# A change to a kernel

A Trainium2 kernel in raw Bass. Each change is traced through the code before it is run; then its result is given, and at the end why.

## The inputs

From the reference program:

~~~python
kernel_name = 'mk_xattn_ffn_d4_seqx_r4_92bfa8'
~~~

The reference program's inputs, by name, type and shape:

~~~text
x: float32 [16, 128, 256]
ctx_1024: float32 [16, 128, 256]
mask_1x1xSxS2_bk0: bool [1, 1, 128, 128]
L0_xattn_Wq: float32 [256, 256]
L0_xattn_bq: float32 [256]
L0_xattn_Wk: float32 [256, 256]
L0_xattn_bk: float32 [256]
L0_xattn_Wv: float32 [256, 256]
L0_xattn_bv: float32 [256]
L0_xattn_Wo: float32 [256, 256]
L0_xattn_bo: float32 [256]
L0_ffn_clip_x: float32 [1]
L0_ffn_clip_down: float32 [1]
L0_ffn_w_gate: float32 [704, 256]
L0_ffn_w_up: float32 [704, 256]
L0_ffn_w_down: float32 [256, 704]
L1_xattn_Wq: float32 [256, 256]
L1_xattn_bq: float32 [256]
L1_xattn_Wk: float32 [256, 256]
L1_xattn_bk: float32 [256]
L1_xattn_Wv: float32 [256, 256]
L1_xattn_bv: float32 [256]
L1_xattn_Wo: float32 [256, 256]
L1_xattn_bo: float32 [256]
L1_ffn_w1: float32 [1024, 256]
L1_ffn_b1: float32 [1024]
L1_ffn_w2: float32 [256, 1024]
L1_ffn_b2: float32 [256]
L2_xattn_Wq: float32 [256, 256]
L2_xattn_bq: float32 [256]
L2_xattn_Wk: float32 [256, 256]
L2_xattn_bk: float32 [256]
L2_xattn_Wv: float32 [256, 256]
L2_xattn_bv: float32 [256]
L2_xattn_Wo: float32 [256, 256]
L2_xattn_bo: float32 [256]
L2_ffn_wi: float32 [1024, 256]
L2_ffn_bi: float32 [1024]
L2_ffn_wo: float32 [256, 1024]
L2_ffn_bo: float32 [256]
L2_ffn_lora_A: float32 [8, 16, 256]
L2_ffn_lora_B: float32 [8, 1024, 16]
L2_ffn_gate_w: float32 [8, 256]
L2_ffn_gate_b: float32 [8]
L3_xattn_q_w: float32 [256, 256]
L3_xattn_k_w: float32 [256, 256]
L3_xattn_norm_w: float32 [256]
L3_xattn_gate_w: float32 [256, 256]
L3_xattn_gate_b: float32 [256]
L3_ffn_Wq: float32 [4, 256, 256]
L3_ffn_bq: float32 [4, 256]
L3_ffn_Wk: float32 [4, 256, 256]
L3_ffn_bk: float32 [4, 256]
L3_ffn_Wv: float32 [4, 256, 256]
L3_ffn_bv: float32 [4, 256]
L3_ffn_Wg1: float32 [256, 128]
L3_ffn_bg1: float32 [128]
L3_ffn_Wg2: float32 [128, 4]
L3_ffn_bg2: float32 [4]
L3_ffn_Wo: float32 [256, 256]
L3_ffn_bo: float32 [256]
~~~

## The kernel

This version passes the check below. Parts that the changes do not touch are left out, as marked.

~~~python
# ... lines 1 to 4 stand in the diff
BF16 = mybir.dt.bfloat16
U8 = mybir.dt.uint8
I32 = mybir.dt.int32
ALU = mybir.AluOpType
ACT = mybir.ActivationFunctionType
AX = mybir.AxisListType
P = 128
NB = 16
D = 256
DC = D // P
# ... lines 15 to 19 left out
NS = 2
TURNS = NB // NS
BANK = 512
# ... lines 23 to 25 left out
HIDDEN = 2.0 ** 100
KEEP = int(P * 0.9)
# ... lines 28 to 35 stand in the diff
        return self.ctx.enter_context(self.nc.sbuf_tensor(f"{self.name}_{name}", shape, dt))
    def ps(self, name, shape, dt=F32):
        return self.ctx.enter_context(self.nc.psum_tensor(f"{self.name}_{name}", shape, dt))
    def sem(self, name):
        s = self.nc.alloc_semaphore(f"{self.name}_{name}")
        self.sems.append(s)
        return s
# ... lines 43 to 52 stand in the diff
def arrived(eng, g, *groups):
# ... lines 54 to 59 left out
class Turned:
    def __init__(self, sec, banks, lots):
        self.banks, self.lots = banks, lots
        self.ps, self.sb = sec.sem("turned_ps"), sec.sem("turned_sb")
    def tensor(self, pe, ident):
        for n, (sources, _) in enumerate(self.lots):
            if n >= 2:
                pe.wait_ge(self.sb, n - 1)
            for m, src in enumerate(sources):
                rows, cols = src.shape[0], src.shape[1]
                mm = pe.transpose(self.banks[n % 2][0:cols, m * P:m * P + rows], src, ident[0:rows, 0:rows])
            mm.then_inc(self.ps, 1)
    def scalar(self, act):
        for n, (sources, dst) in enumerate(self.lots):
            act.wait_ge(self.ps, n + 1)
            rows = sources[0].shape[0]
            ps = self.banks[n % 2][:, :].rearrange("p (m r) -> p m r", r=P)
            act.copy(dst, ps[:, 0:len(sources), 0:rows]).then_inc(self.sb, 1)
# ... lines 78 to 84 left out
class LayerNorm:
    def __init__(self, sec, g, kept=None):
        self.g = g
        self.std, self.t1, self.t2 = sec.sb("ln_std", [P, NB]), sec.sb("ln_t1", [P, NB]), sec.sb("ln_t2", [P, NB])
        self.r0, self.rstd = sec.sb("ln_r0", [P, NB]), sec.sb("ln_rstd", [P, NB, 1])
        self.mv = sec.sb("ln_mv", [P, NB, 2])
        if kept:
# ... lines 92 to 98 stand in the diff
            dve.wait_ge(self.s_step, 4 * n + k)
        var, r0, t1, t2 = self.mv[:, lo:hi, 1], self.r0[:, lo:hi], self.t1[:, lo:hi], self.t2[:, lo:hi]
        for b in range(lo, hi):
            ins = dve.bn_aggr(self.mv[:, b, :], self.g.stats[:, b, :])
        ins.then_inc(self.s_aggr, 1)
# ... lines 104 to 109 left out
    def scalar_part(self, act, n, lo, hi):
        act.wait_ge(self.s_aggr, n + 1)
# ... lines 112 to 117 left out
    def vector_norm(self, dve, s, b):
        dve.tensor_scalar(self.xn[s][:, :], self.g.x[:, b, :], self.mv[:, b, 0:1], self.rstd[:, b, :],
                          ALU.subtract, ALU.mult).then_inc(self.s_xn[s], 1)
class Rsqrt:
    STEPS = 12
    def __init__(self, sec, name, width):
        self.v, self.t, self.y = (sec.sb(f"{name}_{n}", [P, width]) for n in ("v", "t", "y"))
        self.u = sec.sb(f"{name}_u", [P, width])
        self.j = sec.sb(f"{name}_j", [P, width], I32)
        self.s = sec.sem(f"{name}_step")
# ... lines 128 to 141 left out
class RsqrtPool:
    def __init__(self, sec, name, width, y=None):
        self.v, self.h, self.t = (sec.sb(f"{name}_{n}", [P, width]) for n in ("v", "h", "t"))
        self.y = sec.sb(f"{name}_y", [P, width])[:, :] if y is None else y
        self.u, self.c = sec.sb(f"{name}_u", [P, width]), sec.sb(f"{name}_c", [P, width])
        self.j = sec.sb(f"{name}_j", [P, width], I32)
        self.s_v, self.s_j, self.s_y = sec.sem(f"{name}_v"), sec.sem(f"{name}_j"), sec.sem(f"{name}_guess")
        self.s = sec.sem(f"{name}_newton")
# ... lines 150 to 170 left out
    def __init__(self, first, v):
        self.first, self.v = first, v
        self.pair = bass.ds(first, NS)
# ... lines 174 to 197 left out
    sec = Section(nc, "setup")
    with sec:
        ctx_nat = sec.sb("ctx_nat", [P, NB, D])
        banks = banks_of(sec)
# ... lines 202 to 274 left out
class Seq:
    def __init__(self, b, s, v, nth, earlier):
        self.b, self.s, self.v, self.nth, self.earlier = b, s, v, nth, earlier
class FixedStep:
    def __init__(self, b, count):
        self.b, self.count = b, count
    def at(self, k):
        b = self.b + k
        if not 0 <= b < self.count:
            return None
        return Seq(b, b % 2, b // 2 + 1, lambda t: NQ * (b // 2) + 1 + t, lambda n: self.at(k - n))
class LoopStep:
    def __init__(self, eng, i, odd, known):
        self.eng, self.i, self.odd, self.known = eng, i, odd, known
# ... lines 289 to 294 left out
    def at(self, k):
        n = self.odd + k
        half = n // 2
        return Seq(2 * self.i + n, n % 2, self.snap(1, half + 1), lambda t: self.snap(NQ, NQ * half + 1 + t),
                   lambda m: self.at(k - m))
def sweep(eng, step, ahead=2, behind=2, count=NB):
# ... lines 301 to 308 left out
    for b in range(last, count + behind):
        step(FixedStep(b, count))
# ... lines 311 to 326 stand in the diff
        sbs = lambda nm, shape, dt=F32: [sec.sb(f"{nm}{s}", shape, dt) for s in range(2)]
# ... lines 328 to 340 left out
        s_set = sec.sem("padding_set")
        if turned:
            s_w_ps, s_w = ({k: sec.sem(f"{n}_{k}") for k in turned} for n in ("turned_ps", "turned"))
# ... lines 344 to 350 left out
        if pruned:
# ... lines 352 to 359 left out
            CS, KT = F[:, 0:P], G[:, 0:P]
            val, s_val, padded = vp, s_vp, vp
        else:
# ... lines 363 to 369 stand in the diff
                return w
            m = mix[s]
            q = {n: m[:, at:at + DC * D].rearrange("p (c n) -> p c n", c=DC) for n, at in g.mixed_at.items()
                 if n[0] == "W"}
            at = g.mixed_at
# ... lines 375 to 378 left out
        def at_step(st, b):
            return kind == MIXED and isinstance(st, FixedStep) and st.b == b
# ... lines 381 to 388 left out
        with sec.block() as block:
            @block.sync
            def _(sp):
# ... lines 392 to 400 left out
                elif later:
                    share = max(3, -(-len(later) // NB))
# ... lines 403 to 407 left out
            def _(pool):
# ... lines 409 to 417 left out
                def step(st):
# ... lines 419 to 434 left out
                    if new:
                        pool.wait_ge(ln.s_xn[new.s], new.v)
                        pool.tensor_tensor(g.x[:, new.b, :], g.x[:, new.b, :], w["bo"], ALU.add
                                           ).then_inc(s_bo[new.s], 1)
                sweep(pool, step)
            @block.tensor
            def _(pe):
                arrived(pe, g, *needs)
                def turn_x(q):
# ... lines 444 to 450 stand in the diff
                        pe.wait_ge(s_xT[nearer.s], nearer.v)
                    turn_x_into(F, q.s)
# ... lines 453 to 487 left out
                def scores(q):
# ... lines 489 to 497 left out
                    for c in range(DC):
                        for j in range(NJ):
                            rows = slice(32 * j, 32 * j + 32)
# ... lines 501 to 552 left out
                def step(st):
# ... lines 554 to 571 left out
                        piece(nxt, project_v)
# ... lines 573 to 585 stand in the diff
                        piece(last, project_out)
                        piece(cur, turn_probs, 2)
                        if kind == MIXED and nxt:
                            pe.wait_ge(s_q[nxt.s], nxt.v)
                        if at_step(st, 0):
                            late.tensor_hidden(pe, F[:, D:2 * D])
                        if at_step(st, 1):
                            late.tensor_logits(pe, F[:, D:2 * D])
# ... lines 594 to 601 stand in the diff
                    mm.then_inc(s_w_ps[k], 1)
                def fill():
                    if turned:
# ... lines 605 to 608 left out
                    for s, bank in ((0, T[1]), (1, G)):
                        pe.wait_ge(ln.s_xn[s], 1)
# ... lines 611 to 622 left out
                    if turned:
# ... lines 624 to 630 stand in the diff
            @block.scalar
            def _(act):
                def exp(q, j):
# ... lines 634 to 644 left out
                def copy_x(q):
                    act.wait_ge(s_xT_ps[q.s], q.v)
                    act.copy(xT[q.s][:, :, :], two(F[:, 0:D])).then_inc(s_xT[q.s], 1)
# ... lines 648 to 663 left out
                def share(q, n):
                    if n == 0 and q.earlier(2):
                        act.wait_ge(s_v[q.earlier(2).s], q.earlier(2).v)
                    mixing.share(act, q, n)
# ... lines 668 to 704 left out
            def _(dve):
# ... lines 706 to 766 left out
                def keep_values(q):
# ... lines 768 to 770 left out
                    for c in range(DC):
                        ins = dve.tensor_tensor(vp[s][:, c * NJ:c * NJ + NJ, 0:4:3, :],
# ... lines 773 to 787 left out
                def step(st):
# ... lines 789 to 792 left out
                            work(q, *args)
# ... lines 794 to 799 stand in the diff
                            copied(dve, q, j)
# ... lines 801 to 815 left out
                    else:
                        if not cur:
                            piece(far, norm_x)
                        if at_step(st, -2):
                            late.vector_seeds(dve)
                        if at_step(st, 2):
                            late.vector_shares(dve)
                        piece(cur, least, 0)
# ... lines 824 to 829 stand in the diff
                        if mixed_here(new):
                            mixing.more(dve, new, 0)
                        if at_step(st, 0):
# ... lines 833 to 840 left out
                        if cur:
# ... lines 842 to 849 stand in the diff
                        if cur and (not isinstance(cur.b, int) or cur.b >= 2):
                            beside[0].row_max(dve, g, cur.b - 2)
                    if kind == PRUNED and cur:
                        beside.round(dve, cur.b)
                def fill():
# ... lines 855 to 863 left out
                    dve.wait_ge(s_set, SETS)
# ... lines 865 to 880 left out
def rounded(eng, out, tmp, src, scalar, sem, n, clip=None):
# ... lines 882 to 888 left out
class GlobalMax:
    def __init__(self, sec, name, bank):
        self.ps, self.one = bank, sec.sb(f"{name}_one", [1, 1])
        self.s_row, self.s_one, self.s_all = sec.sem(f"{name}_row"), sec.sem(f"{name}_one"), sec.sem(f"{name}_all")
    def tensor(self, pe, g, col, s_col, n):
        pe.wait_ge(s_col, n)
        pe.transpose(self.ps[0:1, 0:P], col, g.ident[:, :]).then_inc(self.s_row, 1)
        pe.wait_ge(self.s_one, 1)
        pe.matmul(self.ps[:, P:P + 1], g.onesP[0:1, :], self.one[:, :], start=True, stop=True
                  ).then_inc(self.s_all, 1)
# ... lines 899 to 903 left out
class FakeQuantWeights:
    def __init__(self, nc, sb, rows, down):
        self.rows, self.down = rows, down
        self.top, self.scale, self.inv = (sb(f"f0_{n}", [P, 2 * FC0 + DC])[:, :] for n in ("top", "scale", "inverse"))
        self.s_zero, self.s_scale, self.s_inv = (nc.alloc_semaphore(f"f0_{n}") for n in ("padding", "scale", "inverse"))
# ... lines 909 to 927 left out
    def __init__(self, nc, sb, rows):
        self.rows = rows
        self.rounded = sb("f1_rounded", [P, NB, D], BF16)[:, :, :]
        self.sums, self.mean = sb("f1_sums", [P, 2, 2])[:, :, :], sb("f1_mean", [P, 2])[:, :]
        self.inv = sb("f1_inverse", [P, 2, NB // 2])[:, :, :]
        self.junk = sb("f1_junk", [P, NB // 4 * D])[:, :]
        self.s_sum = nc.alloc_semaphore("f1_sums_made")
        self.s_scaled, self.s_clipped = nc.alloc_semaphore("f1_scaled"), nc.alloc_semaphore("f1_clipped")
# ... lines 936 to 947 left out
        row, scale = self.rows[:, k, :], self.inv.rearrange("p w k -> p (w k)")[:, bass.ds(k, 1)]
# ... lines 949 to 954 left out
    sec = Section(nc, "L0f")
    with sec:
        ln = LayerNorm(sec, g)
        banks = [sec.ps(f"bank{n}", [P, BANK]) for n in range(8)]
# ... lines 959 to 1173 left out
    sec = Section(nc, "L1f")
    F = 1024
    FC = F // P
    with sec:
        ln = LayerNorm(sec, g)
        H, T2 = ([[sec.ps(f"{n}{s}_{m}", [P, BANK]) for m in range(2)] for s in range(NS)] for n in (
            "hidden", "h_turned"))
# ... lines 1181 to 1416 left out
    def __init__(self, sec, name, rows, groups, n):
        self.shape = [rows, groups, n]
        self.m, self.f = (sec.sb(f"{name}_{k}", [rows, 2, groups]) for k in ("m", "f"))
        self.c, self.d, self.one = (sec.sb(f"{name}_{k}", [rows, 2, groups, n]) for k in ("c", "d", "one"))
        self.rest = sec.sb(f"{name}_rest", self.shape)
        self.s = sec.sem(f"{name}_step")
# ... lines 1423 to 1440 left out
def lora_ffn(nc, g, w):
    sec = Section(nc, "L2f")
    E, R, F = 8, 16, 1024
    FC = F // P
    with sec:
        ln = LayerNorm(sec, g)
        U = [[sec.ps(f"inner{s}_{t}", [P, BANK]) for t in range(2)] for s in range(NS)]
        X, Y = ([sec.ps(f"{n}{s}", [P, BANK]) for s in range(NS)] for n in ("x_turned", "y_ps"))
# ... lines 1449 to 1453 left out
        lg, dl, diff = sec.sb("logits", [P, NS, E]), sec.sb("dl", [P, NS, E + 1]), sec.sb("diff", [P, NS, E])
        den, rden, vs, warm = (sec.sb(n, [P, k]) for n, k in (("den", NS), ("rden", NS), ("vs", NS), ("warm", 1)))
        tk = TopTwo(sec, "top", P, NS, E)
# ... lines 1457 to 1482 left out
        (s_xT_ps, s_xT, s_xTb, s_t_ps, s_lg, s_ta, s_taT_ps, s_taT, s_first, s_y_ps, s_y, s_x) = (
            sec.per_stream(n) for n in ("xT_ps", "xT", "xTb", "lora_ps", "logits", "masked", "maskedT_ps",
                                        "maskedT", "first_made", "y_ps", "y", "x_done"))
# ... lines 1486 to 1488 left out
        s_dl, s_e, s_vs, s_diff, s_den, s_rden = (sec.sem(n) for n in (
            "shifted", "exp", "val_sum", "mask_diff", "den", "inverse_den"))
        s_bo2 = sec.sem("bo2")
        with sec.block() as block:
# ... lines 1493 to 1617 left out
                pool.tensor_tensor(bo2[:, :], w["bo"], w["bo"], ALU.add).then_inc(s_bo2, 1)
            @block.vector
            def _(dve):
# ... lines 1621 to 1630 left out
                        dve.tensor_tensor(lg[:, s, :], X[s][:, D + P:D + P + E], w["gate_b"], ALU.add
                                          ).then_inc(s_lg[s], 1)
# ... lines 1633 to 1648 left out
                def step(old, cur, nxt):
# ... lines 1650 to 1684 left out
                    if cur:
                        dve.wait_ge(s_e, cur.v)
                        dve.tensor_reduce(den[:, :], dl[:, :, 0:E], AX.X, ALU.add).then_inc(s_den, 1)
                        dve.wait_ge(s_den, cur.v)
                        dve.reciprocal(rden[:, :], den[:, :]).then_inc(s_rden, 1)
# ... lines 1690 to 1694 left out
class Place:
    def __init__(self, nc, sb, name):
        self.nc, self.put, self.name = nc, sb, name
    def sb(self, name, shape, dt=F32):
        return self.put(f"{self.name}_{name}", shape, dt)
    def sem(self, name):
# ... lines 1701 to 1706 stand in the diff
        self.g, self.w, self.lo, self.n, self.groups = g, w, lo, n, n // 4
        self.var, self.mean = g.kept_mv[:, lo:lo + n, 1], g.kept_mv[:, lo:lo + n, 0]
        self.rstd = g.kept_rstd[:, lo:lo + n, 0]
        self.rs = RsqrtPool(at, "rs", n, self.rstd)
        self.share, self.r, self.mr = (at.sb(k, [P, n]) for k in ("token_share", "r", "mr"))
        self.spread_r, self.rows = at.sb("spread_r", [P, n, 32]), at.sb("pooled_rows", [P, D])
        self.corr, self.pooled, self.hid = at.sb("correction", [P, n]), at.sb("pooled", [P, DC, n]), at.sb("hid", [HID, n])
# ... lines 1714 to 1724 stand in the diff
        pool.memset(self.rs.c[:, :], 1.5).then_inc(self.s_set, 1)
# ... lines 1726 to 1823 stand in the diff
        self.g = g
        self.mix = [at.sb(f"mix{s}", [P, g.mixw]) for s in range(2)]
        self.s_share, self.s_mixed = ([[at.sem(f"{nm}{n}_{s}") for s in range(2)] for n in range(2)]
                                      for nm in ("share", "mixed"))
        self.lots = (slice(0, g.mixed_at["Wv"]), slice(g.mixed_at["Wv"], g.mixw))
    def share(self, act, q, n):
        g, lot = self.g, self.lots[n]
        first = act.value_load(g.chosen[0:1, q.b, 0:1], min_val=0, max_val=3)
        act.activation(self.mix[q.s][:, lot], g.experts[:, first, lot], ACT.Copy, scale=g.gates[:, q.b, 0, :]
                       ).then_inc(self.s_share[n][q.s], 1)
    def more(self, dve, q, n):
        g, lot = self.g, self.lots[n]
        second = dve.value_load(g.chosen[0:1, q.b, 1:2], min_val=0, max_val=3)
        dve.wait_ge(self.s_share[n][q.s], q.v)
# ... lines 1838 to 1844 stand in the diff
    with sec:
        ln = LayerNorm(sec, g)
        X, L, H = ([sec.ps(f"{n}{s}", [P, BANK]) for s in range(NS)] for n in ("turned", "logits_ps", "h_tilde"))
        ZG, ZQ = sec.ps("gate_ps", [P, BANK]), sec.ps("query_ps", [P, BANK])
# ... lines 1849 to 1852 left out
        xn, nm, mem = (many(4, n, [P, D]) for n in ("xnorm", "nm", "mem"))
# ... lines 1854 to 1868 left out
        with sec.block() as block:
# ... lines 1870 to 1876 left out
            def _(pe):
# ... lines 1878 to 1885 left out
                def turn(n):
                    pe.wait_ge(s_xn, n + 1)
                    pe.wait_ge(s_nm, n + 1)
                    if n >= 2:
                        pe.wait_ge(s_t, n - 1)
# ... lines 1891 to 1895 left out
                def query(n):
                    pe.wait_ge(s_t, n + 1)
                    if n == 0:
                        pe.wait_ge(s_qk, 1)
                    else:
                        pe.wait_ge(s_q, n)
# ... lines 1902 to 1905 left out
                    mm.then_inc(s_q_ps, 1)
# ... lines 1907 to 1918 stand in the diff
                    mm.then_inc(s_g_ps, 1)
                def logits(n):
                    pe.wait_ge(s_q, n + 1)
                    if n >= 2:
                        pe.wait_ge(s_lg, n - 1)
                        pe.wait_ge(s_pT, n - 1)
# ... lines 1925 to 1930 left out
                def turn_probs(n):
                    pe.wait_ge(s_p, n + 1)
                    if n >= 2:
                        pe.wait_ge(s_pT, n - 1)
# ... lines 1935 to 1937 left out
                def mix(n):
                    pe.wait_ge(s_pT, n + 1)
# ... lines 1940 to 1951 stand in the diff
                def step(n, has):
# ... lines 1953 to 1965 left out
            def _(act):
# ... lines 1967 to 1969 left out
                act.copy(qk[:, :, :], ZG[:, :].rearrange("p (c n) -> p c n", c=DC)).then_inc(s_qk, 1)
                def step(n, has):
# ... lines 1972 to 1975 left out
                    if has(2):
# ... lines 1977 to 1979 left out
                        act.copy(xnT[n % 2][:, :, :, :], X[n % 2][:, :].rearrange("p (n c t) -> p n c t", n=2, c=DC)
                                 ).then_inc(s_t, 1)
                    if has(1):
# ... lines 1983 to 1985 left out
                        act.copy(qT[(n + 1) % 2][:, :, :], two(ZQ[:, 0:D])).then_inc(s_q, 1)
# ... lines 1987 to 2005 stand in the diff
                late.pool_set(pool)
# ... lines 2007 to 2013 stand in the diff
                arrived(dve, g, "L3_xattn")
                ln.vector_start(dve)
                dve.tensor_tensor(ms[:, :], ln.mv[:, :, 1], ln.rstd[:, :, 0], ALU.mult).then_inc(s_ms, 1)
                dve.wait_ge(s_ms, 1)
                dve.tensor_tensor(ms[:, :], ms[:, :], ln.rstd[:, :, 0], ALU.mult).then_inc(s_ms, 1)
                dve.wait_ge(s_ms, 2)
                r = rs.vector(dve, ms[:, :], 1.0, 1e-6, 1)
                def normalise(n):
                    if n >= 4:
                        dve.wait_ge(s_base, n - 3)
                    dve.tensor_scalar(xn[n % 4][:, :], g.x[:, n, :], ln.mv[:, n, 0:1], ln.rstd[:, n, :],
                                      ALU.subtract, ALU.mult).then_inc(s_xn, 1)
                    dve.wait_ge(s_xn, n + 1)
                    dve.scalar_tensor_tensor(out=nm[n % 4][:, :], in0=xn[n % 4][:, :], scalar=r[:, n:n + 1],
                                             in1=w["norm_w"], op0=ALU.mult, op1=ALU.mult).then_inc(s_nm, 1)
                def hide(n):
# ... lines 2030 to 2033 left out
                    dve.tensor_tensor(lgt[k][:, :, :], L[k][:, 0:D].rearrange("p (k t) -> p k t", k=2),
                                      g.causal[:, :, :], ALU.add).then_inc(s_lg, 1)
                    dve.wait_ge(s_lg, n + 1)
                    dve.tensor_reduce(mx[k][:, 0:1], lgt[k][:, :, :], AX.XY, ALU.max).then_inc(s_mx, 1)
                    dve.wait_ge(s_mx, n + 1)
# ... lines 2039 to 2058 stand in the diff
                    dve.wait_ge(s_tz, n + 1)
                    dve.scalar_tensor_tensor(out=d[k][:, :], in0=z[k][:, :], scalar=1.0, in1=d[k][:, :],
# ... lines 2061 to 2068 left out
                    dve.bn_stats(g.stats[:, n, :], g.x[:, n, :])
# ... lines 2070 to 2075 stand in the diff
                    if has(3):
                        normalise(n + 3)
                    if has(-1):
# ... lines 2079 to 2094 stand in the diff
        s_out = sec.sem("out")
        with sec.block() as block:
# ... lines 2097 to 2100 left out
def program(nc, a, out):
    g = Globals()
    with ExitStack() as whole:
        scope = [whole]
        def sb(name, shape, dt=F32):
            return scope[-1].enter_context(nc.sbuf_tensor(name, shape, dt))
        g.loads, g.counts = [], {"x": 1}
        g.loaded = {"x": nc.alloc_semaphore("x_loaded")}
        def loading(what, dst, src):
            if what not in g.loaded:
                g.loaded[what] = nc.alloc_semaphore(f"{what}_loaded")
                g.counts[what] = 0
            g.counts[what] += 1
            g.loads.append((dst, src, what))
        def load(what, name, shape, src, dt=F32):
            t = sb(name, shape, dt)
            t = t[tuple(slice(None) for _ in shape)]
            loading(what, t, src)
            return t
        def matrix(what, name):
            r, n = a[name].shape
            return load(what, name, [P, r // P, n], a[name].rearrange("(c p) n -> p c n", p=P))
        def column(what, name):
            return load(what, name, [P, a[name].shape[0] // P], a[name].rearrange("(c p) -> p c", p=P))
        def row(what, name):
            return load(what, name, [P, a[name].shape[0]], a[name].partition_broadcast(P))
        g.x = sb("x_all", [P, NB, D])
        g.stats = sb("stats", [P, NB, 6])
        g.ctxT = sb("ctxT_all", [P, NB, DC, P])
        g.ident, g.hmask, g.causal = sb("ident", [P, P]), sb("hmask", [P, HC]), sb("causal", [P, 2, P])
        g.early, g.kept_mv, g.kept_rstd = sb("early", [P, 1]), sb("kept_mv", [P, NB, 2]), sb("kept_rstd", [P, NB, 1])
        g.minus_quarter = sb("minus_quarter", [P, 2])
        g.pad, g.pads = sb("pad", [1, PADS]), 0
        g.order, g.hidden, g.identb = sb("order", [P, 8]), sb("hidden", [P, P], BF16), sb("identb", [P, P], BF16)
        g.gates, g.chosen = sb("gates", [P, NB, 2, 1]), sb("chosen", [1, NB, 2], I32)
# ... lines 2136 to 2144 left out
        w2 = xattn(2)
        scope.append(whole.enter_context(ExitStack()))
        w0, f0 = xattn(0), {}
        rows, full = sb("L0_ffn_gate_up", [P, 2 * FC0, D])[:, :, :], F0 // P * P
        for n, k in enumerate(("gate", "up")):
            src, at = a[f"L0_ffn_w_{k}"], n * FC0
# ... lines 2151 to 2164 left out
        later = [load for load in g.loads if load[2] not in ("L0_xattn", "mask")]
        later.sort(key=lambda load: load[2][:2] == "L2")
# ... lines 2167 to 2169 left out
        turned_attention(nc, g, "L1a", PRUNED, w1, ["L1_xattn"], (), q3)
        bitlinear_ffn(nc, g, f1, q3)
# ... lines 2172 to 2186 stand in the diff
        for k in ("Wk", "bk", "bq", "Wq", "Wv", "bv"):
# ... lines 2188 to 2191 left out
        for e in range(E3):
            for k, at in g.mixed_at.items():
# ... lines 2194 to 2199 left out
                else:
                    loading("L3_ffn", g.experts[:, e, at:at + DC], src.rearrange("(c p) -> p c", p=P))
# ... lines 2202 to 2213 stand in the diff
        t, lots = dict(w), {}
        for k in ("Wq", "Wk", "Wv", "Wo"):
            t[k] = ctx.enter_context(nc.sbuf_tensor(f"{name}_{k}T", [P, DC, D], F32))[:, :, :]
            lots[k] = square_lot(w[k], t[k])[0]
        attention(nc, g, name, kind, t, lots, needs, later, beside)
# ... lines 2219 to 2238 left out
~~~

## The check

Each version is built for the chip and then run in the instruction-level simulator with its race detector on. The run must end, and the outputs must be finite and agree with the reference within bounds. A version can fail by a data race, a semaphore race, a deadlock, NaN or inf, wrong values, a read of memory that it has not written, or a refusal by the build. The simulator fills memory that was never written with NaN and refuses most reads of bytes that still belong to an earlier tile.

## Change 1, to the kernel above

~~~diff
--- before.py
+++ after.py
@@ -1,4 +1,4 @@
-from contextlib import ExitStack
+from contextlib import ExitStack, nullcontext
 import concourse.bass as bass
 from concourse import mybir
 F32 = mybir.dt.float32
@@ -28,8 +28,8 @@
 NDROP = P - KEEP
 PADS = 64
 class Section:
-    def __init__(self, nc, name):
-        self.nc, self.name, self.ctx, self.sems = nc, name, ExitStack(), []
+    def __init__(self, nc, name, outer=None):
+        self.nc, self.name, self.ctx, self.sems, self.outer = nc, name, ExitStack(), [], outer
     def __enter__(self):
         return self
     def sb(self, name, shape, dt=F32):
@@ -43,10 +43,12 @@
     def per_stream(self, name):
         return [self.sem(f"{name}{s}") for s in range(NS)]
     def block(self):
-        return self.nc.Block()
+        return self.nc.Block() if self.outer is None else nullcontext(self.outer.opened)
     def __exit__(self, *exc):
         self.ctx.__exit__(*exc)
-        if exc[0] is None and self.sems:
+        if self.outer is not None:
+            self.outer.sems += self.sems
+        elif exc[0] is None and self.sems:
             self.nc.clear_and_free_semaphores(self.sems)
             self.nc.all_engine_barrier()
         return False
@@ -92,7 +94,7 @@
             self.mv, self.rstd = kept
         self.xn = [sec.sb(f"xn{s}", [P, D]) for s in range(NS)]
         self.s_aggr, self.s_std, self.s_step = sec.sem("ln_aggr"), sec.sem("ln_std"), sec.sem("ln_step")
-        self.s_xn = sec.per_stream("xn")
+        self.s_xn = [sec.sem(f"xn{s}") for s in range(NS)]
     def vector_part(self, dve, n, lo, hi):
         def link(k, ins):
             ins.then_inc(self.s_step, 1)
@@ -311,16 +313,19 @@
 PLAIN, PRUNED, MASKED, MIXED = range(4)
 NJ = 4
 COPIES = {PLAIN: "vvav", PRUNED: "aaaa", MASKED: "vvav", MIXED: "vvav"}
-def attention(nc, g, name, kind, w, turned, needs, later=(), beside=None):
-    sec = Section(nc, name)
+def attention(nc, g, name, kind, w, turned, needs, later=(), beside=None, after=None):
+    sec = Section(nc, name, after and after.sec)
     pruned = kind == PRUNED
     first_step = 2 if kind == MIXED else 0
     LAG = 2 if pruned else 1
     with sec:
-        ln = LayerNorm(sec, g, (g.kept_mv, g.kept_rstd) if kind == MIXED else None)
-        S = [sec.ps(f"scores{j}", [P, BANK]) for j in range(NJ)]
-        T = [sec.ps(f"probsT{n}", [P, BANK]) for n in range(2)]
-        F, G = sec.ps("projected", [P, BANK]), sec.ps("values", [P, BANK])
+        if after:
+            ln, (S, T, F, G) = beside[2], after.banks
+        else:
+            ln = LayerNorm(sec, g)
+            S = [sec.ps(f"scores{j}", [P, BANK]) for j in range(NJ)]
+            T = [sec.ps(f"probsT{n}", [P, BANK]) for n in range(2)]
+            F, G = sec.ps("projected", [P, BANK]), sec.ps("values", [P, BANK])
         two = lambda ap: ap.rearrange("p (c t) -> p c t", c=DC)
         OT, RT, Y = two(G[:, 0:D]), two(G[:, D:2 * D]), G[:, 0:D]
         by_two = lambda ap: ap.rearrange("p (j a e) -> p j a e", a=2, e=DH)
@@ -363,7 +368,7 @@
             val, s_val, padded = v, s_v, v
         SETS = 4 if pruned else 2
         if kind == MIXED:
-            mixing, late = beside
+            mixing, late = beside[:2]
             mix, s_mixed = mixing.mix, mixing.s_mixed
         def weights(s):
             if kind != MIXED:
@@ -444,7 +449,7 @@
                     pe.wait_ge(ln.s_xn[q.s], q.v)
                     before, nearer = q.earlier(2), q.earlier(1)
                     if kind == MIXED and isinstance(q.b, int) and q.b == 3:
-                        pe.wait_ge(late.s_hid, 1)
+                        pe.wait_ge(late.by_scalar, late.HIDDEN)
                     if before:
                         pe.wait_ge(s_v[before.s], before.v)
                     elif nearer:
@@ -573,13 +578,15 @@
                     else:
                         piece(cur, scores)
                         piece(new, turn_x)
+                        if at_step(st, 0):
+                            late.tensor_sums(pe, T[0][:, 0:D])
                         piece(prev, turn_probs, 3)
                         piece(nxt, project_k, new, prev)
                         piece(last, values)
                         piece(last, turn_recips)
                         if at_step(st, 0):
                             late.tensor_turn(pe, T[1])
-                            pe.wait_ge(late.s_pool, 2)
+                            pe.wait_ge(late.by_vector, late.POOLED)
                         piece(cur, turn_probs, 0)
                         piece(nxt, project_q)
                         piece(cur, turn_probs, 1)
@@ -594,8 +601,6 @@
                         if at_step(st, 2):
                             late.tensor_spread(pe, F[:, D:2 * D])
                         piece(nxt, project_v)
-                        if at_step(st, -1):
-                            late.tensor_sums(pe, T[0][:, 0:D])
                 def turn_weight(k):
                     for m, src in enumerate(turned[k]):
                         mm = pe.transpose(turned_in[k][:, m * P:m * P + P], src, g.ident[:, :])
@@ -624,7 +629,9 @@
                         turn_weight("Wo")
                         for k in ("Wq", "Wo"):
                             w_turned(pe, k)
-                if kind != MIXED:
+                if kind == MIXED:
+                    after.tensor(pe)
+                else:
                     fill()
                 pe.wait_ge(s_set, SETS)
                 sweep(pe, step, ahead=first_step)
@@ -794,6 +801,8 @@
                     def norm_x(q):
                         if kind == MIXED and isinstance(q.b, int) and q.b == 2:
                             dve.wait_ge(s_xT_ps[0], 1)
+                        if kind == MIXED and isinstance(q.b, int) and q.b < 2:
+                            return
                         ln.vector_norm(dve, q.s, q.b)
                     def mine(q, j):
                         if q and COPIES[kind][j] == "v":
@@ -824,6 +833,8 @@
                         piece(prev, row_factors)
                         mine(prev, 3)
                         piece(cur, least, 1)
+                        if at_step(st, 0):
+                            late.vector_rows(dve, T[0][:, 0:D])
                         piece(nxt, add_k)
                         piece(cur, least, 2)
                         piece(cur, least, 3)
@@ -842,8 +853,6 @@
                             piece(far, norm_x)
                         mine(cur, 2)
                     piece(nxt, add_v)
-                    if at_step(st, -1):
-                        late.vector_rows(dve, T[0][:, 0:D])
                     if at_step(st, 1):
                         late.vector_choice(dve)
                     if kind == PLAIN:
@@ -1701,6 +1710,10 @@
         return self.nc.alloc_semaphore(f"{self.name}_{name}")
 class ExpertGates:
     E, HID = 4, 128
+    AGGREGATED, ROWS, CORRECTION, POOLED, LOGITS, TOP, SHARES, GATES = 1, 2, 3, 4, 5, 6, 7, 11
+    SUMS, TURNED, HIDDEN_PS, LOGITS_PS, SPREAD_PS = 1, 2, 3, 4, 5
+    HIDDEN, EXP = 1, 2
+    R, FACTORS = 1, 6
     def __init__(self, nc, sb, name, g, w, lo, n):
         at = Place(nc, sb, name)
         E, HID = self.E, self.HID
@@ -1714,11 +1727,9 @@
         self.lg, self.dg, self.sw, self.wt = (at.sb(k, s) for k, s in (
             ("logits", [n, E]), ("spread", [n, n, E]), ("shares", [n, 4]), ("shares_and_places", [n, E])))
         self.tk = TopTwo(at, "top", n, 1, E)
-        (self.s_set, self.s_aggr, self.s_r, self.s_spread, self.s_sum, self.s_rows, self.s_turned, self.s_pool,
-         self.s_hid_ps, self.s_hid, self.s_lg_ps, self.s_lg, self.s_top, self.s_e, self.s_st, self.s_g_ps,
-         self.s_gates) = (at.sem(k) for k in (
-             "set", "aggregated", "r", "factors_spread", "sums", "rows_kept", "rows_turned", "pooled", "hidden_ps",
-             "hidden", "logits_ps", "logits", "top", "exp", "steps", "gates_ps", "gates_made"))
+        self.s_set = at.sem("set")
+        self.by_vector, self.by_tensor, self.by_scalar, self.by_pool = (at.sem(f"by_{k}") for k in (
+            "vector", "tensor", "scalar", "pool"))
     def pool_set(self, pool):
         pool.memset(self.spread_r[:, :, :], 0.0).then_inc(self.s_set, 1)
         pool.memset(self.share[:, :], 1.0 / P).then_inc(self.s_set, 1)
@@ -1726,98 +1737,98 @@
     def vector_seeds(self, dve):
         for b in range(self.lo, self.lo + self.n):
             ins = dve.bn_aggr(self.g.kept_mv[:, b, :], self.g.stats[:, b, :])
-        ins.then_inc(self.s_aggr, 1)
-        dve.wait_ge(self.s_aggr, 1)
+        ins.then_inc(self.by_vector, 1)
+        dve.wait_ge(self.by_vector, self.AGGREGATED)
         self.rs.vector(dve, self.var, 1.0, LN_EPS, 1)
     def pool_factors(self, pool):
         pool.wait_ge(self.s_set, 3)
         pool.wait_ge(self.rs.s_y, 1)
         self.rs.pool(pool, 1)
         flat, k = self.spread_r[:, :, :].rearrange("p b m -> p (b m)"), self.groups
-        pool.tensor_tensor(self.r[:, :], self.rstd, self.share[:, :], ALU.mult).then_inc(self.s_r, 1)
+        pool.tensor_tensor(self.r[:, :], self.rstd, self.share[:, :], ALU.mult).then_inc(self.by_pool, 1)
         for j in range(4):
             pool.tensor_tensor(flat[:, 32 * j:32 * j + (k - 1) * 129 + 1:129], self.rstd[:, j:self.n:4],
-                               self.share[:, 0:k], ALU.mult).then_inc(self.s_spread, 1)
-        pool.wait_ge(self.s_r, 1)
-        pool.tensor_tensor(self.mr[:, :], self.r[:, :], self.mean, ALU.mult).then_inc(self.s_spread, 1)
+                               self.share[:, 0:k], ALU.mult).then_inc(self.by_pool, 1)
+        pool.wait_ge(self.by_pool, self.R)
+        pool.tensor_tensor(self.mr[:, :], self.r[:, :], self.mean, ALU.mult).then_inc(self.by_pool, 1)
     def tensor_sums(self, pe, out):
-        pe.wait_ge(self.s_spread, 5)
+        pe.wait_ge(self.by_pool, self.FACTORS)
         for k in range(self.groups):
             for j in range(4):
                 b = 4 * k + j
                 mm = pe.matmul(out[32 * j:32 * j + 32, :], self.spread_r[:, b, :], self.g.x[:, self.lo + b, :],
                                start=(k == 0), stop=(k == self.groups - 1))
-        mm.then_inc(self.s_sum, 1)
+        mm.then_inc(self.by_tensor, 1)
     def vector_rows(self, dve, out):
-        dve.wait_ge(self.s_sum, 1)
-        dve.tensor_copy(self.rows[:, :], out).then_inc(self.s_rows, 1)
+        dve.wait_ge(self.by_tensor, self.SUMS)
+        dve.tensor_copy(self.rows[:, :], out).then_inc(self.by_vector, 1)
     def tensor_turn(self, pe, out):
-        pe.wait_ge(self.s_rows, 1)
+        pe.wait_ge(self.by_vector, self.ROWS)
         pick = self.g.ident[:, :].rearrange("p (j m) -> p j m", m=32)[:, :, 0:self.groups]
         for c in range(DC):
             pe.matmul(out[:, c * self.n:(c + 1) * self.n], self.rows[:, c * P:c * P + P], pick, start=True, stop=True)
         pe.matmul(out[:, DC * self.n:(DC + 1) * self.n], self.g.onesP[:, :], self.mr[:, :], start=True, stop=True
-                  ).then_inc(self.s_turned, 1)
+                  ).then_inc(self.by_tensor, 1)
     def vector_pooled(self, dve, out):
         n = self.n
-        dve.wait_ge(self.s_turned, 1)
-        dve.tensor_copy(self.corr[:, :], out[:, DC * n:(DC + 1) * n]).then_inc(self.s_pool, 1)
-        dve.wait_ge(self.s_pool, 1)
+        dve.wait_ge(self.by_tensor, self.TURNED)
+        dve.tensor_copy(self.corr[:, :], out[:, DC * n:(DC + 1) * n]).then_inc(self.by_vector, 1)
+        dve.wait_ge(self.by_vector, self.CORRECTION)
         for c in range(DC):
             ins = dve.tensor_tensor(self.pooled[:, c, :].rearrange("p (k j) -> p j k", j=4),
                                     out[:, c * n:(c + 1) * n].rearrange("p (j k) -> p j k", j=4),
                                     self.corr[:, :].rearrange("p (k j) -> p j k", j=4), ALU.subtract)
-        ins.then_inc(self.s_pool, 1)
+        ins.then_inc(self.by_vector, 1)
     def tensor_hidden(self, pe, out):
-        pe.wait_ge(self.s_pool, 2)
+        pe.wait_ge(self.by_vector, self.POOLED)
         for c in range(DC):
             mm = pe.matmul(out[0:self.HID, 0:self.n], self.w["Wg1"][:, c, :], self.pooled[:, c, :], start=(c == 0),
                            stop=(c == DC - 1))
-        mm.then_inc(self.s_hid_ps, 1)
+        mm.then_inc(self.by_tensor, 1)
     def scalar_hidden(self, act, out):
-        act.wait_ge(self.s_hid_ps, 1)
+        act.wait_ge(self.by_tensor, self.HIDDEN_PS)
         act.activation(self.hid[:, :], out[0:self.HID, 0:self.n], ACT.Relu, bias=self.w["bg1"][:, 0:1]
-                       ).then_inc(self.s_hid, 1)
+                       ).then_inc(self.by_scalar, 1)
     def tensor_logits(self, pe, out):
-        pe.wait_ge(self.s_hid, 1)
+        pe.wait_ge(self.by_scalar, self.HIDDEN)
         pe.matmul(out[0:self.n, 0:self.E], self.hid[:, :], self.w["Wg2"][:, 0, :], start=True, stop=True
-                  ).then_inc(self.s_lg_ps, 1)
+                  ).then_inc(self.by_tensor, 1)
     def vector_logits(self, dve, out):
         n = self.n
-        dve.wait_ge(self.s_lg_ps, 1)
-        dve.tensor_tensor(self.lg[:, :], out[0:n, 0:self.E], self.w["bg2"][0:n, :], ALU.add).then_inc(self.s_lg, 1)
+        dve.wait_ge(self.by_tensor, self.LOGITS_PS)
+        dve.tensor_tensor(self.lg[:, :], out[0:n, 0:self.E], self.w["bg2"][0:n, :], ALU.add).then_inc(self.by_vector, 1)
     def vector_choice(self, dve):
-        dve.wait_ge(self.s_lg, 1)
+        dve.wait_ge(self.by_vector, self.LOGITS)
         self.tk.vector(dve, self.g, self.lg[:, :].unsqueeze(1), 1)
         dve.tensor_scalar(self.sw[:, 0:1], self.tk.m[:, 1:2], self.tk.m[:, 0:1], None, ALU.subtract
-                          ).then_inc(self.s_top, 1)
+                          ).then_inc(self.by_vector, 1)
     def scalar_share(self, act):
-        act.wait_ge(self.s_top, 1)
-        act.activation(self.sw[:, 1:2], self.sw[:, 0:1], ACT.Exp).then_inc(self.s_e, 1)
+        act.wait_ge(self.by_vector, self.TOP)
+        act.activation(self.sw[:, 1:2], self.sw[:, 0:1], ACT.Exp).then_inc(self.by_scalar, 1)
     def vector_shares(self, dve):
         sw, wt, n, E = self.sw, self.wt, self.n, self.E
-        dve.wait_ge(self.s_e, 1)
-        dve.tensor_scalar(sw[:, 2:3], sw[:, 1:2], 1.0, None, ALU.add).then_inc(self.s_st, 1)
-        dve.wait_ge(self.s_st, 1)
-        dve.reciprocal(sw[:, 2:3], sw[:, 2:3]).then_inc(self.s_st, 1)
-        dve.wait_ge(self.s_st, 2)
+        dve.wait_ge(self.by_scalar, self.EXP)
+        dve.tensor_scalar(sw[:, 2:3], sw[:, 1:2], 1.0, None, ALU.add).then_inc(self.by_vector, 1)
+        dve.wait_ge(self.by_vector, self.SHARES)
+        dve.reciprocal(sw[:, 2:3], sw[:, 2:3]).then_inc(self.by_vector, 1)
+        dve.wait_ge(self.by_vector, self.SHARES + 1)
         dve.tensor_tensor(wt[:, 1:2], sw[:, 2:3], sw[:, 1:2], ALU.mult)
         dve.tensor_copy(wt[:, 0:1], sw[:, 2:3])
-        dve.tensor_scalar(wt[:, 2:4], self.tk.f[:, :, 0], -1.0, 8.0, ALU.mult, ALU.add).then_inc(self.s_st, 1)
-        dve.wait_ge(self.s_st, 3)
+        dve.tensor_scalar(wt[:, 2:4], self.tk.f[:, :, 0], -1.0, 8.0, ALU.mult, ALU.add).then_inc(self.by_vector, 1)
+        dve.wait_ge(self.by_vector, self.SHARES + 2)
         dve.tensor_tensor(self.dg[:, :, :], self.g.ident[0:n, 0:n].unsqueeze(2).to_broadcast([n, n, E]),
-                          wt[:, :].unsqueeze(1).to_broadcast([n, n, E]), ALU.mult).then_inc(self.s_st, 1)
+                          wt[:, :].unsqueeze(1).to_broadcast([n, n, E]), ALU.mult).then_inc(self.by_vector, 1)
     def tensor_spread(self, pe, out):
-        pe.wait_ge(self.s_st, 4)
+        pe.wait_ge(self.by_vector, self.SHARES + 3)
         pe.matmul(out[:, 0:self.n * self.E], self.g.onesP[0:self.n, :], self.dg[:, :, :], start=True, stop=True
-                  ).then_inc(self.s_g_ps, 1)
+                  ).then_inc(self.by_tensor, 1)
     def vector_gates(self, dve, out):
         n, E, bs = self.n, self.E, slice(self.lo, self.lo + self.n)
-        dve.wait_ge(self.s_g_ps, 1)
+        dve.wait_ge(self.by_tensor, self.SPREAD_PS)
         spread = out[:, 0:n * E].rearrange("p (b e) -> p b e", e=E)
         dve.tensor_copy(self.g.gates[:, bs, :, 0], spread[:, :, 0:2])
         dve.tensor_scalar(self.g.chosen[:, bs, :], spread[0:1, :, 2:4], float(E - 1), 0.0, ALU.min, ALU.max
-                          ).then_inc(self.s_gates, 1)
+                          ).then_inc(self.by_vector, 1)
 class Mixing:
     def __init__(self, nc, sb, g):
         at = Place(nc, sb, "mixing")
@@ -1838,7 +1849,7 @@
         dve.scalar_tensor_tensor(out=self.mix[q.s][:, lot], in0=g.experts[:, second, lot],
                                  scalar=g.gates[:, q.b, 1, :], in1=self.mix[q.s][:, lot], op0=ALU.mult, op1=ALU.add
                                  ).then_inc(self.s_mixed[n][q.s], 1)
-def gated_attention(nc, g, w, ctx_dram, gates, mixing):
+def gated_attention(nc, g, w, ctx_dram, gates, mixing, ln3, then):
     sec = Section(nc, "L3a")
     SCALE = D ** -0.5
     gates, late = gates
@@ -1907,12 +1918,14 @@
                 def gate(n):
                     if n >= 1:
                         pe.wait_ge(s_z, n)
+                    if n == 11:
+                        gates.tensor_sums(pe, ZG[:, D:2 * D])
                     if n == 12:
-                        gates.tensor_sums(pe, ZG[:, D:2 * D])
+                        gates.tensor_hidden(pe, ZG[:, D:2 * D])
                     if n == 13:
-                        gates.tensor_hidden(pe, ZG[:, D:2 * D])
+                        pe.wait_ge(gates.by_scalar, gates.HIDDEN)
                     if n == 14:
-                        pe.wait_ge(gates.s_hid, 1)
+                        gates.tensor_spread(pe, ZG[:, D:2 * D])
                     for c in range(DC):
                         mm = pe.matmul(ZG[:, 0:D], xnT[n % 2][:, 0, c, :], gwT[:, c, :], start=(c == 0),
                                        stop=(c == DC - 1))
@@ -1940,12 +1953,10 @@
                     pe.wait_ge(s_mem[n % 4], 16 * (n // 4 + 1))
                     if n >= 2:
                         pe.wait_ge(s_d1, n - 1)
+                    if n == 10:
+                        gates.tensor_turn(pe, H[n % 2][:, D:2 * D])
                     if n == 11:
-                        gates.tensor_turn(pe, H[n % 2][:, D:2 * D])
-                    if n == 12:
                         gates.tensor_logits(pe, H[n % 2][:, D:2 * D])
-                    if n == 14:
-                        gates.tensor_spread(pe, H[n % 2][:, D:2 * D])
                     pe.matmul(H[n % 2][:, 0:D], pT[n % 2][:, 0, :], nm[n % 4][:, :], start=True, stop=False)
                     pe.matmul(H[n % 2][:, 0:D], pT[n % 2][:, 1, :], mem[n % 4][:, :], start=False, stop=True
                               ).then_inc(s_h, 1)
@@ -1987,19 +1998,20 @@
                     if has(0):
                         act.wait_ge(s_pT_ps, n + 1)
                         act.copy(pT[n % 2][:, :, :], two(L[n % 2][:, D:2 * D])).then_inc(s_pT, 1)
-                    if n == 14:
-                        gates.scalar_share(act)
                     if has(1):
                         act.wait_ge(s_z, n + 2)
-                        if n == 12:
+                        if n == 11:
                             gates.scalar_hidden(act, ZG[:, D:2 * D])
                         act.activation(z[(n + 1) % 2][:, :], z[(n + 1) % 2][:, :], ACT.Tanh, scale=0.5
                                        ).then_inc(s_tz, 1)
+                    if n == 12:
+                        gates.scalar_share(act)
+                    if n == 14:
+                        act.wait_ge(gates.by_vector, gates.GATES)
+                        mixing.share(act, FixedStep(0, NB).at(0), 0)
+                    if n == 15:
+                        mixing.share(act, FixedStep(0, NB).at(0), 1)
                 each_step(2, step)
-                act.wait_ge(gates.s_gates, 1)
-                for b in range(1):
-                    for n in range(2):
-                        mixing.share(act, FixedStep(b, NB).at(0), n)
             @block.gpsimd
             def _(pool):
                 gates.pool_set(pool)
@@ -2007,7 +2019,7 @@
                 for n in range(NB):
                     pool.wait_ge(s_nm, n + 1)
                     pool.tensor_tensor(g.x[:, n, :], g.x[:, n, :], xn[n % 4][:, :], ALU.add).then_inc(s_base, 1)
-                    if n == 12:
+                    if n == 11:
                         gates.pool_factors(pool)
             @block.vector
             def _(dve):
@@ -2039,20 +2051,20 @@
                     dve.tensor_scalar(mx[k][:, 1:2], mx[k][:, 0:1], -SCALE, None, ALU.mult).then_inc(s_nb, 1)
                 def take_gate(n):
                     dve.wait_ge(s_g_ps, n + 1)
-                    if n == 12:
+                    if n == 11:
                         gates.vector_rows(dve, ZG[:, D:2 * D])
+                    if n == 14:
+                        gates.vector_gates(dve, ZG[:, D:2 * D])
                     dve.tensor_tensor(z[n % 2][:, :], ZG[:, 0:D], w["gate_b"], ALU.add).then_inc(s_z, 1)
                 def put_out(n):
                     k = n % 2
                     dve.reciprocal(den[k][:, 1:2], den[k][:, 0:1]).then_inc(s_rd, 1)
                     dve.wait_ge(s_rd, n + 1)
                     dve.wait_ge(s_h, n + 1)
+                    if n == 10:
+                        gates.vector_pooled(dve, H[k][:, D:2 * D])
                     if n == 11:
-                        gates.vector_pooled(dve, H[k][:, D:2 * D])
-                    if n == 12:
                         gates.vector_logits(dve, H[k][:, D:2 * D])
-                    if n == 14:
-                        gates.vector_gates(dve, H[k][:, D:2 * D])
                     dve.scalar_tensor_tensor(out=d[k][:, :], in0=H[k][:, 0:D], scalar=den[k][:, 1:2],
                                              in1=xn[n % 4][:, :], op0=ALU.mult, op1=ALU.subtract).then_inc(s_d1, 1)
                     dve.wait_ge(s_d1, n + 1)
@@ -2070,6 +2082,8 @@
                 def step(n, has):
                     if has(0):
                         hide(n)
+                    if n == 13:
+                        gates.vector_shares(dve)
                     if has(-1):
                         dve.wait_ge(s_p, n)
                         put_out(n - 1)
@@ -2079,16 +2093,23 @@
                         statistics(n - 1)
                     if has(1):
                         take_gate(n + 1)
-                    if n == 9:
+                    if n == 8:
                         gates.vector_seeds(dve)
-                    if n == 13:
+                    if n == 12:
                         gates.vector_choice(dve)
-                    if n == 14:
-                        gates.vector_shares(dve)
+                    if n in (14, 15):
+                        ln3.vector_norm(dve, n - 14, n - 14)
+                    if n in (15, 16):
+                        mixing.more(dve, FixedStep(0, NB).at(0), n - 15)
                 each_step(3, step)
-                for b in range(1):
-                    for n in range(2):
-                        mixing.more(dve, FixedStep(b, NB).at(0), n)
+            class After:
+                banks = L + H, [ZG, ZQ], X[0], X[1]
+                @staticmethod
+                def tensor(pe):
+                    for s in (s_t, s_lg, s_pT, s_d1, s_z, s_q):
+                        pe.wait_ge(s, NB)
+            After.sec, sec.opened = sec, block
+            then(After)
 def finish(nc, g, out):
     sec = Section(nc, "finish")
     with sec:
@@ -2172,15 +2193,6 @@
         scope.pop().close()
         scope.append(whole.enter_context(ExitStack()))
         g.loads = []
-        f2 = {k: matrix("L2_ffn", f"L2_ffn_{k}") for k in ("wi", "wo")}
-        f2["lora_A"] = load("L2_ffn", "L2_ffn_lora_A", [P, D], a["L2_ffn_lora_A"].rearrange("e r d -> (e r) d"))
-        f2["gate_w"] = load("L2_ffn", "L2_ffn_gate_w", [8, D], a["L2_ffn_gate_w"])
-        f2["lora_B"] = sb("L2_ffn_lora_B", [P, 8, P])[:, :, :]
-        for f in range(8):
-            loading("L2_ffn", f2["lora_B"][:, f, :].rearrange("p (e r) -> p e r", e=8),
-                    a["L2_ffn_lora_B"][:, f * P:f * P + P, :].rearrange("e p r -> p e r"))
-        f2["bi"] = column("L2_ffn", "L2_ffn_bi")
-        f2.update({k: row("L2_ffn", f"L2_ffn_{k}") for k in ("bo", "gate_b")})
         a3 = {k: matrix("L3_xattn", f"L3_xattn_{k}") for k in ("q_w", "k_w", "gate_w")}
         a3.update({k: row("L3_xattn", f"L3_xattn_{k}") for k in ("norm_w", "gate_b")})
         E3, g.mixed_at, g.mixw = 4, {}, 0
@@ -2202,12 +2214,25 @@
         f3 = {k: matrix("L3_ffn", f"L3_ffn_{k}") for k in ("Wo", "Wg1", "Wg2")}
         f3.update({k: row("L3_ffn", f"L3_ffn_{k}") for k in ("bo", "bg2")})
         f3["bg1"] = column("L3_ffn", "L3_ffn_bg1")
-        turned_attention(nc, g, "L2a", MASKED, w2, ["L2_xattn"], g.loads)
+        rest, g.loads = g.loads, []
+        scope.append(whole.enter_context(ExitStack()))
+        f2 = {k: matrix("L2_ffn", f"L2_ffn_{k}") for k in ("wi", "wo")}
+        f2["lora_A"] = load("L2_ffn", "L2_ffn_lora_A", [P, D], a["L2_ffn_lora_A"].rearrange("e r d -> (e r) d"))
+        f2["gate_w"] = load("L2_ffn", "L2_ffn_gate_w", [8, D], a["L2_ffn_gate_w"])
+        f2["lora_B"] = sb("L2_ffn_lora_B", [P, 8, P])[:, :, :]
+        for f in range(8):
+            loading("L2_ffn", f2["lora_B"][:, f, :].rearrange("p (e r) -> p e r", e=8),
+                    a["L2_ffn_lora_B"][:, f * P:f * P + P, :].rearrange("e p r -> p e r"))
+        f2["bi"] = column("L2_ffn", "L2_ffn_bi")
+        f2.update({k: row("L2_ffn", f"L2_ffn_{k}") for k in ("bo", "gate_b")})
+        turned_attention(nc, g, "L2a", MASKED, w2, ["L2_xattn"], g.loads + rest)
         lora_ffn(nc, g, f2)
+        scope.pop().close()
+        ln3 = LayerNorm(Place(nc, sb, "L3f"), g, (g.kept_mv, g.kept_rstd))
         gates = [ExpertGates(nc, sb, n, g, f3, lo, NB // 2) for n, lo in (("early_gates", 0), ("late_gates", NB // 2))]
         mixing = Mixing(nc, sb, g)
-        gated_attention(nc, g, a3, a["ctx_1024"], gates, mixing)
-        attention(nc, g, "L3f", MIXED, f3, None, ["L3_ffn"], (), (mixing, gates[1]))
+        gated_attention(nc, g, a3, a["ctx_1024"], gates, mixing, ln3, lambda after: attention(
+            nc, g, "L3f", MIXED, f3, None, ["L3_ffn"], (), (mixing, gates[1], ln3), after))
         finish(nc, g, out)
 def turned_attention(nc, g, name, kind, w, needs, later=(), beside=None):
     with ExitStack() as ctx:
~~~

### Trace

1. Hunks in order.
- `nullcontext`, `Section(outer)`: a nested section uses the outer block and hands its semaphores to the outer one.
- `LayerNorm.s_xn` is built with `sec.sem`.
- `attention(after=...)` takes the banks from `After` and `ln` from `beside`.
- The late gates' sums and rows move from step -1 to step 0.
- `norm_x` returns for b < 2.
- `ExpertGates` uses four counters, `by_vector`, `by_tensor`, `by_scalar`, `by_pool`.
- The L3a gate stages move one or more steps earlier; `ln3.vector_norm` and `mixing.share`/`more` enter the steps.
- `After` chains L3f inside L3a's block.
- `f2` gets its own scope.

2. Counters. `by_vector`: seeds 1, rows 2, correction 3, pooled 4, logits 5, top 6. `vector_shares` then gives 7, 8, 9, 10, and gates 11. The waits are `SHARES`=7, +1=8, +2=9, +3=10, and `GATES`=11. `by_tensor`: 1 to 5 for sums, turn, hidden, logits, spread. `by_scalar`: 1, 2. `by_pool`: r gives 1, four spreads reach 5, mr 6, which is `FACTORS`. Each counter has one incrementing engine, so `R`=1 can only be met by the r instruction first. Closed.

3. Does the vector order in L3a match those numbers? Seeds at n=8, rows in `take_gate(11)` (step 10), pooled in `put_out(10)` (step 11), logits in `put_out(11)` (step 12), choice at the end of 12, shares at 13 after `hide(13)`, gates in `take_gate(14)` (step 13). The order is 1, 2, 3-4, 5, 6, 7-10, 11. It agrees.

4. Can the new waits lock? PE `gate(12)` waits for POOLED from DVE step 11, before `take_gate(12)`. ACT n=11 waits `s_z` 13, from `take_gate(12)`, then HIDDEN_PS. PE `mix(11)` waits HIDDEN from ACT n=11. ACT n=12 waits TOP from the end of DVE step 12, and DVE 13 waits EXP. PE `gate(14)` waits for 10, which needs `hide(13)` and so logits(13). The PE step order is left out, but the old `gate(13)` waited for `put_out(11)` behind `hide(12)`, so logits(12) had to precede gate(13). The same spacing serves here.

5. PSUM in L3a. ZG's upper half takes sums at gate 11 after `s_z` ≥ 11, hidden at 12 after `s_z` ≥ 12 (the rows read precedes that increment), and spread at 14. Gate 13 waits `by_scalar` HIDDEN, so ACT's read is finished. H takes turn at 10 and logits at 11 behind `s_d1`. No two engines meet in a bank.

6. Bank handover: `After.tensor` waits for `s_t, s_lg, s_pT, s_d1, s_z, s_q` at 16. These cover the readers of X, L, L's upper half, H, ZG and ZQ. All L3f reads follow a PE write. The handover holds.

7. New `vector_norm` at n=14, 15 for b=0, 1: kept_rstd comes from Pool, ordered by `by_pool` 6, then SUMS, then `vector_rows`. x[0] and x[1] were finished many steps earlier. Pool's later `bo` addition waits `ln.s_xn`. The return in `norm_x` leaves `s_xn[s]` at 1 for v=1. Correct.

8. `mixing`: ACT n=14 waits GATES 11 and n=15 takes lot 1; DVE n=15 and 16 wait `s_share`. DVE's `value_load` of `chosen` comes before its wait, but the chosen write of step 13 lies before own-semaphore waits in `hide(14)` (`s_lg` ≥ 15). Closed.

9. Late gates at step 0: PE sums go into T[0], DVE rows after `least` 1, and PE turn comes after `project_k`. DVE passes `add_k` and then pooled. `turn_probs(cur, 0)` into T waits for POOLED. No loop is seen.

10. `f2` scope: it is freed after `lora_ffn`, whose section ends in a barrier; the `rest` loads go to buffers allocated before it. SBUF and semaphore totals with L3a and L3f live together cannot be formed from the printed lines.

11. Who orders `g.stats`? `dve.bn_stats(g.stats[:, n, :], g.x[:, n, :])` carries no increment. Step 8 runs `statistics(7)`, then `take_gate(9)`, then `vector_seeds`, whose last `dve.bn_aggr(self.g.kept_mv[:, b, :], self.g.stats[:, b, :])` has b=7. The only wait between is `s_g_ps` ≥ 10. PE's gate(9) waits `s_z` ≥ 9, an increment of `take_gate(8)` in step 7, issued before `bn_stats` of 7. So no wait proves stats[7] landed. Before the change seeds stood at n=9, behind `hide(9)`'s wait on DVE's own `s_lg` ≥ 10, issued after that write.

12. Late half: `statistics(15)` is in step 16, then `mixing.more`, whose wait is `s_share[1][0]` from ACT n=15. The L3f DVE prologue has `s_set`, a Pool count. At step -2 `norm_x` returns at once, and `late.vector_seeds` reads stats[15]. The old section exit with its all-engine barrier stood between; it is now absent. No printed wait covers the write.

13. Does engine order close this? The Trainium skill's VectorE page says the DRAIN does not make a same-engine read after write safe, though one intervening DVE op removed the stale read in measurement. Here a few ops intervene, so silicon would likely read fresh bytes. The code, however, waits on its own increments even across other ops (`dve.wait_ge(self.by_vector, self.LOGITS)`, `pool.wait_ge(self.by_pool, self.R)`). A detector that orders by semaphores would see nothing between write and read.

14. Weighing: counters, banks and gate stages close. The riskiest accesses are the `bn_aggr` reads of stats[7] at n=8 and of stats[15] at step -2, both without an ordering semaphore on every schedule. The forecast is a data race on `g.stats`, met first at n=8. The remaining doubt is whether DVE issue distance is accepted.

Verdict before the run: it fails with a data race (chance of passing: 45 in 100).

### Result

The version failed with a data race.

~~~text
RaceCondition: Single-core race (core 0)
READ(stats) without proper synchronization with prior op WRITE(stats) which is DVE instruction #2085, but this READ is only synchronized with DVE instructions through #2082.
Prior Instruction I-9368 : DVE BNStats out=[dt.float32@stats_set+42:[[96, 128], [1, 6]]] in=[dt.float32@x_all_set+1792:[[4096, 128], [1, 256]]] 
Current Instruction I-9378 : DVE BNStatsAggregate out=[dt.float32@kept_mv_set+14:[[32, 128], [1, 2]]] in=[dt.float32@stats_set+42:[[96, 128], [1, 6]]]  update:S[early_gates_by_vector]++1
~~~

## Trying a fix

Steps 11 and 12 found it: `stats_set+42` is stats[7], written by DVE #2085 with proof only through #2082, read by `early_gates`. A repair must supply counted proof or an explicit drain after `bn_stats` for both seed reads; a counter keeps the earlier stages in place.

~~~diff
--- before.py
+++ after.py
@@ -2079,5 +2079,6 @@
                     dve.wait_ge(s_x, n + 1)
                     apart(dve, g)
-                    dve.bn_stats(g.stats[:, n, :], g.x[:, n, :])
+                    dve.bn_stats(g.stats[:, n, :], g.x[:, n, :]).then_inc(s_bn_stats, 1)
+                s_bn_stats = sec.sem("bn_stats_landed")
                 def step(n, has):
                     if has(0):
@@ -2095,4 +2096,5 @@
                         take_gate(n + 1)
                     if n == 8:
+                        dve.wait_ge(s_bn_stats, 8)
                         gates.vector_seeds(dve)
                     if n == 12:
@@ -2103,4 +2105,5 @@
                         mixing.more(dve, FixedStep(0, NB).at(0), n - 15)
                 each_step(3, step)
+                dve.wait_ge(s_bn_stats, NB)
             class After:
                 banks = L + H, [ZG, ZQ], X[0], X[1]
~~~

Each `bn_stats` adds one, so 8 proves stats[0] to stats[7] before the early seeds and `NB` proves stats[15] before the late ones. Both counts are reached by earlier DVE instructions, so no lock can follow if `statistics` runs once per sequence, as is likely. One more semaphore is taken. The greater risk is a second race that this one hid, most likely where L3f now follows L3a without a barrier. Chance of passing: 74 in 100.

The patched version passed the check.

The run confirms that counted completion satisfies the checker; it was not made on a chip. The patch cures the fault, at the cost of one semaphore and two DVE waits, and every stage keeps its step. The wait for `NB` was not tested alone, and no run showed a race on stats[15]. It could also stand directly before `late.vector_seeds(dve)`, with the semaphore handed over through `After`. The forecast's count rests on left-out lines and says so.

## Why change 1 failed

The deciding rule comes from the message: a DVE read needs synchronization with the earlier DVE write. Before the change, `hide(9)`'s wait on `s_lg` gave it to the early seeds, and the section's exit barrier to the late ones. The skill's VectorE page measured that one intervening DVE op removes the stale read. The gate's `tensor_tensor` and seven aggregates intervene here, so a chip would likely be unharmed, though that measurement is no ordering guarantee: the same page reports that AWS's compiler also treats a same-engine read after write as needing a semaphore.

The trace in hindsight. The forecast was right. Step 11 decided it and holds: the exact write, read and slot. The result settles step 14's doubt: issue distance does not satisfy the checker. Step 12's second fault, stats[15], was never shown by a run; the patched version has it closed by the wait for `NB`. Step 10 left the space total open, and the failing run already showed that the build accepts it; the patched version adds one semaphore and passes too. Steps 6 and 9 rested partly on left-out lines.

To carry over. When a consumer is moved one pipeline step earlier, or a section's closing barrier is removed, find for each same-engine read an explicit drain after the write, or the wait that follows, directly or through other engines' waits, from an increment on the write or on a later compute instruction of that engine. A `bn_stats` without its own increment depends on a later one, on an explicit drain or on a section's closing barrier.
